# A change to a kernel

A Trainium2 kernel in raw Bass. Each change is traced through the code before it is run; then its result is given, and at the end why.

## The inputs

From the reference program:

~~~python
kernel_name = 'mk_metaformer_d1_conv_nchw2048_r4_ada68d'
_drawn_inputs = setup_inputs
def setup_inputs(seed: int=0):
    np.random.seed(seed)
    _w = jnp.asarray
    def _rec_inputs():
        import jax
        import jax.numpy as jnp
        _gk = jax.random.key(seed)
        x = -7.109e-05 + 0.9999 * jax.random.normal(jax.random.fold_in(_gk, 1), (8, 512, 16, 16), jnp.float32)
        return x
    x = _rec_inputs()
    def _L0_conv_setup():
        import jax, jax.numpy as jnp
        import numpy as np
        BN_EPS = 1e-05
        key = jax.random.key(seed)
        k1, k2 = jax.random.split(key)
        B, C, H, W = (8, 512, 16, 16)
        x = jax.random.normal(k1, (B, C, H, W), dtype=jnp.float32)
        cfc_w = jax.random.normal(k2, (C, 3), dtype=jnp.float32) * 0.1
        bn_w = jnp.ones((C,), dtype=jnp.float32)
        bn_b = jnp.zeros((C,), dtype=jnp.float32)
        return {'x': x, 'cfc_w': cfc_w, 'bn_w': bn_w, 'bn_b': bn_b}
    _L0_conv_all = _L0_conv_setup()
    _L0_conv_in = {k: v for k, v in _L0_conv_all.items() if k in ('cfc_w', 'bn_w', 'bn_b')}
    del _L0_conv_all
    def _L0_ffn_setup():
        import jax, jax.numpy as jnp
        import numpy as np
        def _glu(x, wg, wu, wd):
            return jax.nn.silu(x @ wg) * (x @ wu) @ wd
        key = jax.random.key(seed)
        ks = jax.random.split(key, 8)
        B, S, H, I, E = (4, 512, 512, 512, 8)
        s = 0.02
        return {'hidden_states': jax.random.normal(ks[0], (B, S, H), jnp.float32), 'router_w': jax.random.normal(ks[1], (E, H), jnp.float32) * s, 'w1': jax.random.normal(ks[2], (E, H, I), jnp.float32) * s, 'v1': jax.random.normal(ks[3], (E, H, I), jnp.float32) * s, 'w2': jax.random.normal(ks[4], (E, I, H), jnp.float32) * s, 'shared_gate': jax.random.normal(ks[5], (I, H), jnp.float32) * s, 'shared_up': jax.random.normal(ks[6], (I, H), jnp.float32) * s, 'shared_down': jax.random.normal(ks[7], (H, I), jnp.float32) * s}
    _L0_ffn_all = _L0_ffn_setup()
    _L0_ffn_in = {k: v for k, v in _L0_ffn_all.items() if k in ('router_w', 'w1', 'v1', 'w2', 'shared_gate', 'shared_up', 'shared_down')}
    del _L0_ffn_all
    return {'x': x, 'L0_conv_cfc_w': _L0_conv_in['cfc_w'], 'L0_conv_bn_w': _L0_conv_in['bn_w'], 'L0_conv_bn_b': _L0_conv_in['bn_b'], 'L0_ffn_router_w': _L0_ffn_in['router_w'], 'L0_ffn_w1': _L0_ffn_in['w1'], 'L0_ffn_v1': _L0_ffn_in['v1'], 'L0_ffn_w2': _L0_ffn_in['w2'], 'L0_ffn_shared_gate': _L0_ffn_in['shared_gate'], 'L0_ffn_shared_up': _L0_ffn_in['shared_up'], 'L0_ffn_shared_down': _L0_ffn_in['shared_down']}
def setup_inputs(seed=0):
    import zlib
    import numpy as np
    out = dict(_drawn_inputs(seed))
    spreads = {'L0_conv_bn_w': (1.0, 0.6), 'L0_conv_bn_b': (0.0, 0.522)}
    factors = {'L0_ffn_router_w': 2.829, 'L0_ffn_w1': 2.685}
    for name, (base, spread) in spreads.items():
        noise = np.random.default_rng([zlib.crc32(name.encode()), seed]).standard_normal(out[name].shape)
        drawn = base * np.exp(spread * noise) if base else spread * noise
        out[name] = jnp.asarray(drawn.astype(out[name].dtype))
    for name, factor in factors.items():
        out[name] = (out[name] * factor).astype(out[name].dtype)
    return out
~~~

## The kernel

This version passes the check below. Parts that the changes do not touch are left out, as marked.

~~~python
from contextlib import ExitStack
import concourse.bass as bass
from concourse import mybir
F32 = mybir.dt.float32
F32R = mybir.dt.float32r
BF16 = mybir.dt.bfloat16
I32 = mybir.dt.int32
U32 = mybir.dt.uint32
ALU = mybir.AluOpType
ACT = mybir.ActivationFunctionType
AX_X = mybir.AxisListType.X
ds = bass.ds
P = 128
# ... lines 14 to 16 left out
BIG = 2.0 ** 100
MEAN, STD, MAX = range(3)
GATE, UP, DOWN = range(3)
HI, LO = range(2)
RING = 4
SEARCH_FROM, SEARCH_TO = -24.0, 24.0
# ... lines 23 to 28 stand in the diff
FLAG_COL, COLS = 12, 16
def program(nc, B, x_tok, conv_par, router, weights, xn_d, z_d, out):
    T, C = x_tok.shape
    TPB = T // B
    NT = T // P
    KC = C // P
    E = router.shape[1] // KC
# ... lines 36 to 44 stand in the diff
        def ps(name, shape, dt=F32):
            return ctx.enter_context(nc.psum_tensor(name, shape, dt))
        def sem(name):
            return ctx.enter_context(nc.semaphore(name))
        x_sb = sb("x_sb", [P, NT, C])
        w_parts = sb("w_parts", [P, 2, 3, 2, KC, C], F32R)
        w_raw = sb("w_raw", [P, 3, KC, C])
        xT = sb("xT", [P, RING, 2, KC, P], F32R)
        tiles = sb("tiles", [P, RING, C])
        hidden = sb("hidden", [P, 2, C])
        hT = sb("hT", [P, 2, 2, KC, P], F32R)
        diag = sb("diag", [P, 2, C], F32R)
        scratch = sb("scratch", [P, 2176])
        xg = tiles
        zg = x_sb[:, 0:RING, :]
        ident = sb("ident", [P, P])
        ones = sb("ones", [P, P])
# ... lines 62 to 69 stand in the diff
        pidx = sb("pidx", [P, 2])
        tile_start = sb("tile_start", [P, NT])
# ... lines 72 to 79 stand in the diff
        bn_parts = sb("bn_parts", [P, 4, 6])
        tok_mv = sb("tok_mv", [P, NT, 2])
        tok_rstd = sb("tok_rstd", [P, NT])
        tok_shift = sb("tok_shift", [P, NT])
# ... lines 84 to 98 stand in the diff
        slotinfo = sb("slotinfo", [P, 3, NB])
        tokidx = sb("tokidx", [P, NB], U32)
        scatidx = sb("scatidx", [P, NB], U32)
        rtmp = tiles[:, :, :].rearrange("p a c -> p (a c)")
        tab = scratch[0:1, 1024:1024 + (NB + 1) * COLS].bitcast(I32).rearrange("p (b c) -> p b c", c=COLS)
        GU = ps("GU", [P, 4, C])
        th = ps("th", [P, C])
        tx = ps("tx", [P, C])
        yb = ps("yb", [P, C])
        mb = ps("mb", [P, C])
        x_in = [sem(f"x_in{b}") for b in range(B)]
        conv_in = sem("conv_in")
        router_in = sem("router_in")
        w_in = [sem(f"w_in{k}") for k in range(3)]
        whi = sem("whi")
        wlo = sem("wlo")
        dve_own = sem("dve_own")
        pool_own = sem("pool_own")
        iotas = sem("iotas")
        consts = sem("consts")
# ... lines 119 to 121 left out
        aT_ready = sem("aT_ready")
        bank_measured = sem("bank_measured")
# ... lines 124 to 139 stand in the diff
        diag_ready = sem("diag_ready")
        gates_spread = sem("gates_spread")
# ... lines 142 to 150 left out
        xn_out = [sem(f"xn_out{u}") for u in range(RING)]
        tx_done = sem("tx_done")
# ... lines 153 to 175 left out
        slots_ready = sem("slots_ready")
        tables = sem("tables")
        RANKS, COUNTS = slice(0, NT * E), slice(NT * E, NT * E + E)
        SLOTS = slice(COUNTS.stop, COUNTS.stop + FIELDS * NB)
        block = ctx.enter_context(nc.Block())
        def gu(parity, which):
            return GU[:, 2 * parity + which, :]
        def wset(q, k, part, kc):
# ... lines 184 to 189 stand in the diff
            return buf[:, ds(t, 1), :].rearrange("p a c -> p (a c)")
        def chosen_flat():
            at = 2 * NT * E + 2 * NT
            return rtmp[:, at:at + NT * E // 2].bitcast(BF16)
# ... lines 194 to 220 left out
        def _(sp):
            def load_w(q, k):
                src = weights[q, k] if isinstance(q, int) else weights[ds(q, 1), k, :, :].rearrange("a p n -> (a p) n")
                sp.dma_start(w_raw[:, k, :, :].rearrange("p k c -> p (k c)"), src).then_inc(w_in[k], 16)
            xv = x_tok.rearrange("(b t p) c -> b p t c", p=P, t=2)
            for b in range(B):
                sp.dma_start(x_sb[:, 2 * b:2 * b + 2, :], xv[b]).then_inc(x_in[b], 16)
            sp.dma_start(conv[:, :], conv_par).then_inc(conv_in, 16)
            sp.dma_start(router_w[:, :, :], router.rearrange("p (k e) -> p k e", k=KC)).then_inc(router_in, 16)
            for k in range(3):
                load_w(0, k)
            for k in range(3):
                sp.wait_ge(wlo, k + 1)
                load_w(1, k)
            def store_xn(t, u):
                sp.wait_ge(xn_ready, t + 1)
                sp.dma_start(xn_d[ds(t * P, P), :], tiles[:, u, :]).then_inc(xn_out[u], 16)
            def store_z(t):
                sp.wait_ge(y_used, t + 1)
# ... lines 240 to 246 stand in the diff
            for k in range(3):
                if k == DOWN:
                    for t in range(NT - RING, NT - 1):
                        store_z(t)
                sp.wait_ge(wlo, 3 + k + 1)
                load_w(2, k)
            store_z(NT - 1)
            with sp.Fori(3, NSETS) as q:
                for k in range(3):
                    sp.wait_ge(wlo, q * 3 + (k - 2))
                    load_w(q, k)
        @block.gpsimd
        def _(pool):
            n_own = [0]
            def own(ins):
                n_own[0] += 1
                ins.then_inc(pool_own, 1)
                pool.wait_ge(pool_own, n_own[0])
            pool.iota(iota_i[:, :], pattern=[[1, P]], base=0, channel_multiplier=0).then_inc(iotas, 1)
            pool.iota(pidx_i[:, :], pattern=[[0, 2]], base=0, channel_multiplier=1).then_inc(iotas, 1)
            pool.memset(powers[:, 0, :], -0.5).then_inc(consts, 1)
            pool.memset(powers[:, 1, :], 0.5).then_inc(consts, 1)
            pool.memset(powers[:, 2, :], -1.0).then_inc(consts, 1)
# ... lines 270 to 293 stand in the diff
                r, m = tok_rstd[:, 2 * b:2 * b + 2], tok_shift[:, 2 * b:2 * b + 2]
                pool.tensor_scalar(m, tok_mv[:, 2 * b:2 * b + 2, 0], -1.0, None, ALU.mult).then_inc(pool_own, 1)
                n_own[0] += 1
                own(pool.tensor_scalar(r, tok_mv[:, 2 * b:2 * b + 2, 1], LN_C_EPS, None, ALU.add))
                own(pool.tensor_tensor(r, r, powers[:, 0, 0:2], ALU.pow))
                pool.tensor_tensor(m, m, r, ALU.mult).then_inc(rstd_a, 1)
            def channel_std(b):
                pool.wait_ge(squares, 2 * (b + 1))
                own(pool.tensor_scalar(z[:, b, 2:4], z[:, b, 2:4], 1.0 / (TPB - 1), None, ALU.mult))
                pool.wait_ge(bank_measured, 2 * b + 1)
                own(pool.tensor_scalar(z[:, b, 0:2], stats[:, b, 0:2, STD], float(TPB) / (TPB - 1), None, ALU.mult))
                pool.tensor_tensor(stats[:, b, :, STD], z[:, b, :], powers[:, 1, 0:KC], ALU.pow).then_inc(std_done, 1)
            for b in range(B):
                token_rstd(b)
                if b >= 2:
                    channel_std(b - 2)
# ... lines 310 to 320 stand in the diff
                if not (isinstance(b, int) and b == 0):
                    pool.wait_ge(gates_spread, b * 2 + (part - 1))
                src = parts[:, b, :] if isinstance(b, int) else parts[:, ds(b, 1), :].rearrange("p a k -> p (a k)")
                pool.tensor_tensor(diag[:, part, :].rearrange("p (k c) -> p k c", k=KC),
                                   ident[:, :].unsqueeze(1).to_broadcast([P, KC, P]),
                                   src.unsqueeze(2).to_broadcast([P, KC, P]), ALU.mult).then_inc(diag_ready, 1)
            def rstd_tile(t, u):
                pool.wait_ge(stats_b, t + 1)
                r = x1_rstd[:, u:u + 1]
                pool.tensor_tensor(r, x1_mv[:, u, 1:2], eps[:, 0:1], ALU.add).then_inc(x1_eps, 1)
# ... lines 331 to 335 left out
            spread_diag(1, HI)
            spread_diag(1, LO)
            rstd_tile(0, 0)
            rstd_tile(1, 1)
            spread_diag(2, HI)
# ... lines 341 to 347 stand in the diff
                        for part in (HI, LO):
                            spread_diag(j * 2 + (3 + u // 2), part)
            split_lo(1, GATE)
# ... lines 351 to 368 left out
            for u in range(RING):
                pool.wait_ge(xn_out[u], 16 * (NT // RING))
            pool.wait_ge(tx_done, NT)
# ... lines 372 to 380 left out
            def fetch_x(b):
                pool.wait_ge(tx_done, NT + b - RING + 1)
# ... lines 383 to 406 left out
        def _(act):
            def split_hi(raw, hi):
                act.activation(hi, raw, ACT.Copy).then_inc(whi, 1)
            act.wait_ge(consts, N_CONSTS)
            act.activation(warm[:, 0:1], eps[:, 0:1], ACT.Sigmoid).then_inc(warmed, 1)
            def token_norm(b):
# ... lines 413 to 415 left out
                for t in (2 * b, 2 * b + 1):
                    act.activation(tiles[:, t % RING, :], x_sb[:, t, :], ACT.Identity, bias=tok_shift[:, t:t + 1],
                                   scale=tok_rstd[:, t:t + 1]).then_inc(a_ready, 1)
            def channel_squares(b):
                aT = GU[:, 2 * (b % 2) + 1, :].rearrange("p (k t) -> p k t", t=TPB)
                junk = scratch[:, P:P + 8 * TPB].rearrange("p (a i k t) -> p a i k t", a=2, i=2, k=2)
# ... lines 422 to 424 left out
                for k in range(2):
                    act.activation(junk[:, b % 2, 0, k, :], aT[:, k, :], ACT.Copy, scale=-1.0 / TPB,
                                   accum_out=neg_mean[:, b, k:k + 1]).then_inc(means, 1)
                act.wait_ge(means, 2 * (b + 1))
                for k in range(2):
                    act.activation(junk[:, b % 2, 1, k, :], aT[:, k, :], ACT.Square, bias=neg_mean[:, b, k:k + 1],
                                   accum_out=z[:, b, 2 + k:3 + k]).then_inc(squares, 1)
            token_norm(0)
            token_norm(1)
            for b in range(B):
# ... lines 435 to 465 stand in the diff
                act.wait_ge(tx_done, n + 1)
                act.activation(xT[:, slot, HI, :, :], tx[:, :].rearrange("p (k t) -> p k t", k=KC), ACT.Copy).then_inc(xhi, 1)
            def silu_gate(n, parity):
                act.wait_ge(g_done, n + 1)
                act.activation(hidden[:, parity, :], gu(parity, GATE), ACT.Silu).then_inc(silu, 1)
            def h_hi(n, parity):
                act.wait_ge(th_done, n + 1)
                act.activation(hT[:, parity, HI, :, :], th[:, :].rearrange("p (k t) -> p k t", k=KC), ACT.Copy).then_inc(hhi, 1)
            norm_a(0, 0)
            norm_a(1, 1)
            norm_a(2, 2)
            norm_a(3, 3)
            act.activation(warm[:, 1:2], eps[:, 0:1], ACT.Silu).then_inc(warmed, 1)
            x_hi(0, 0)
            x_hi(1, 1)
# ... lines 481 to 493 stand in the diff
            x_hi(NT, 0)
            h_hi(NT - 1, 1)
            silu_gate(NT, 0)
            x_hi(NT + 1, 1)
            for k in (GATE, UP):
                act.wait_ge(w_in[k], 16 * 3)
                act.wait_ge(u_done, NT)
                split_hi(w_raw[:, k, :, :], w_parts[:, 0, k, HI, :, :])
            def next_set(entries):
                other, first, loaded, _, *due = entries
                for k in range(3):
                    with act.If(due[k] > 0):
                        act.wait_ge(w_in[k], loaded)
                        act.wait_ge(y_done if k == DOWN else u_done, first + NT)
                        split_hi(w_raw[:, k, :, :], w_parts[:, ds(other, 1), k, HI, :, :].rearrange("p a k c -> p (a k) c"))
            def step(b, u, j, base):
# ... lines 510 to 514 left out
            def last(b, u, j, base):
# ... lines 516 to 520 left out
        def _(dve):
            n_own = [0]
            def note(ins):
                n_own[0] += 1
                ins.then_inc(dve_own, 1)
            def settle():
                dve.wait_ge(dve_own, n_own[0])
            def own(ins):
                note(ins)
                settle()
            dve.wait_ge(iotas, 2)
            dve.tensor_scalar(pidx_i[:, 1:2], pidx_i[:, 1:2], TPART - 1, None, ALU.bitwise_and).then_inc(dve_own, 1)
            n_own[0] += 1
            own(dve.tensor_copy(iota_f[:, :], iota_i[:, :]))
            own(dve.tensor_copy(pidx[:, :], pidx_i[:, :]))
# ... lines 536 to 547 stand in the diff
                    dve.wait_ge(x_in[tokens], 16)
                    for h in range(2):
                        note(dve.bn_stats(bn_parts[:, h, :], x_sb[:, 2 * tokens + h, :]))
                if channels is not None:
                    aT = GU[:, 2 * (channels % 2):2 * (channels % 2) + 2, :].rearrange("p a (h t) -> p a h t", t=TPB)
# ... lines 553 to 560 left out
                if channels is not None:
                    for k in range(2):
                        note(dve.bn_aggr(stats[:, channels, k, 0:2], bn_parts[:, 2 + k, :]))
                    dve.tensor_reduce(stats[:, channels, 0:2, MAX], aT[:, 0, :, :], AX_X, ALU.max).then_inc(bank_measured, 1)
                    dve.wait_ge(squares, 2 * (channels + 1))
                    dve.tensor_reduce(stats[:, channels, 2:4, MAX], aT[:, 1, :, :], AX_X, ALU.max).then_inc(bank_measured, 1)
                settle()
            for b in range(B + 2):
                measure(b if b < B else None, b - 2 if b >= 2 else None)
            dve.wait_ge(consts, N_CONSTS)
            note(dve.tensor_copy(ones_r[:, :], ones[:, :]))
# ... lines 572 to 621 stand in the diff
            own(dve.tensor_tensor(stats_tmp[:, :, :], stats_f, cw, ALU.mult))
            own(dve.tensor_reduce(z[:, :, :], stats_tmp[:, :, :].rearrange("p b (k s) -> p b k s", s=3), AX_X, ALU.add))
            bnw = conv[:, 3 * KC:4 * KC].unsqueeze(1).to_broadcast([P, B, KC])
            bnb = conv[:, 4 * KC:5 * KC].unsqueeze(1).to_broadcast([P, B, KC])
            own(dve.scalar_tensor_tensor(out=z[:, :, :], in0=z[:, :, :], scalar=-1.0 / (1.0 + BN_EPS) ** 0.5, in1=bnw, op0=ALU.mult, op1=ALU.mult))
            dve.tensor_tensor(z[:, :, :], z[:, :, :], bnb, ALU.subtract).then_inc(z_ready, 1)
            def gate_tile(t, u, batch):
# ... lines 629 to 631 left out
                dve.tensor_tensor(buf, buf, mb[:, :], ALU.mult).then_inc(gate_used, 1)
                dve.wait_ge(gate_used, t + 1)
                dve.tensor_tensor(xt, xt, buf, ALU.add).then_inc(x1_ready, 1)
# ... lines 635 to 640 left out
            def norm_tile(t, u):
                dve.wait_ge(rstd_b, t + 1)
                dve.tensor_scalar(tiles[:, u, :], tile_of(x_sb, t), x1_mv[:, u, 0:1], x1_rstd[:, u:u + 1], ALU.subtract, ALU.mult).then_inc(xn_ready, 1)
            def x_lo(n, slot):
                dve.wait_ge(xhi, n + 1)
                dve.tensor_tensor(xT[:, slot, LO, :, :], tx[:, :].rearrange("p (k t) -> p k t", k=KC),
                                  xT[:, slot, HI, :, :].bitcast(F32), ALU.subtract).then_inc(xlo, 1)
            def keep_logits(t, u):
                dve.wait_ge(logits, t + 1)
                dve.tensor_copy(logit_parts[:, t, :] if isinstance(t, int) else tile_of(logit_parts, t), th[:, 0:2 * E]).then_inc(logits_used, 1)
            def h_lo(n, parity):
                dve.wait_ge(hhi, n + 1)
                dve.tensor_tensor(hT[:, parity, LO, :, :], th[:, :].rearrange("p (k t) -> p k t", k=KC),
                                  hT[:, parity, HI, :, :].bitcast(F32), ALU.subtract).then_inc(hlo, 1)
            def gated(n, parity):
                dve.wait_ge(silu, n + 1)
                dve.wait_ge(u_done, n + 1)
                dve.tensor_tensor(hidden[:, parity, :], hidden[:, parity, :], gu(parity, UP), ALU.mult).then_inc(hid_ready, 1)
            def add_shared(t):
                dve.wait_ge(y_done, t + 1)
                xt = tile_of(x_sb, t)
                dve.tensor_tensor(xt, xt, yb[:, :], ALU.add).then_inc(y_used, 1)
# ... lines 663 to 674 left out
            keep_logits(1, 1)
            x_lo(3, 3)
# ... lines 677 to 683 stand in the diff
                    gate_tile(t, u, j * 2 + (2 + u // 2))
                    norm_tile(t, u)
# ... lines 686 to 690 left out
            def carve(space, at, *widths):
                cuts = [at + sum(widths[:i]) for i in range(len(widths) + 1)]
                return [space[:, i:j] for i, j in zip(cuts, cuts[1:])]
            def by_tile(v):
                return v.rearrange("p (t e) -> p t e", e=E)
# ... lines 696 to 702 stand in the diff
            field = field.bitcast(BF16).rearrange("p (t f) -> p t f", f=FIELDS)
            blk = blk.bitcast(BF16).rearrange("p (t b) -> p t b", b=NB)
            inblk, sel = slot_matrices()
            sel = sel.rearrange("p t (f b) -> p t f b", f=FIELDS)
            inT = [P, NT, E]
            def choose():
                dve.wait_ge(logits_used, NT)
                for u in range(RING):
                    dve.wait_ge(xn_out[u], 16 * (NT // RING))
                own(dve.tensor_tensor(L, logit_parts[:, :, 0:E], logit_parts[:, :, E:2 * E], ALU.add))
                own(dve.tensor_reduce(mx, L, AX_X, ALU.max))
                dve.tensor_scalar(route_w[:, :], mx, -1.0, None, ALU.mult).then_inc(w_ready, 1)
# ... lines 715 to 718 left out
                dve.tensor_tensor(chosen, best.unsqueeze(2).to_broadcast(inT), rev, ALU.is_equal).then_inc(chosen_ready, 1)
            def place():
# ... lines 721 to 735 left out
                dve.tensor_tensor(inblk, iota_f[:, :].unsqueeze(1).to_broadcast([P, NT, P]),
                                  slot_bj[:, 1, :].unsqueeze(2).to_broadcast([P, NT, P]), ALU.is_equal).then_inc(sel_ready, 1)
# ... lines 738 to 752 left out
            def slot_tables():
# ... lines 754 to 764 left out
                dve.tensor_tensor(wgt, wgt, S[:, 3, :], ALU.add).then_inc(slots_ready, 1)
# ... lines 766 to 781 left out
            def block_table():
# ... lines 783 to 802 left out
                note(dve.tensor_copy(tab[0:1, 0:NB, 0:TOTAL_COL + 1], ft[:, :, 0:TOTAL_COL + 1]))
                own(dve.tensor_copy(tab[0:1, 0:NB, OTHER_COL:FLAG_COL + 3], ft[:, :, OTHER_COL:FLAG_COL + 3]))
                dve.engine_nop().then_inc(tables, 1)
            def next_set(entries, ks):
# ... lines 807 to 813 stand in the diff
            def add_routed(n, b, u, count):
                dve.wait_ge(y_done, n + 1)
                dve.wait_ge(zg_in[u], count)
                dve.scalar_tensor_tensor(out=zg[:, u, :], in0=yb[:, :], scalar=slotinfo[:, 2, ds(b, 1)], in1=zg[:, u, :],
                                         op0=ALU.mult, op1=ALU.add).then_inc(y_used, 1)
# ... lines 819 to 839 left out
            def step(b, u, j, base):
# ... lines 841 to 847 left out
            def last(b, u, j, base):
# ... lines 849 to 854 left out
        def _(pe):
            pe.wait_ge(consts, N_CONSTS)
            for b in range(B):
                if b >= 2:
                    pe.wait_ge(bank_measured, 2 * (b - 1))
                    pe.wait_ge(squares, 2 * (b - 1))
                aT = GU[:, 2 * (b % 2):2 * (b % 2) + 2, :].rearrange("p a (h t) -> p (a h) t", t=TPB)
                for h in range(2):
                    t = 2 * b + h
                    pe.wait_ge(a_ready, t + 1)
# ... lines 865 to 882 stand in the diff
                for part in (HI, LO):
                    pe.wait_ge(diag_ready, b * 2 + (1 + part))
                    mm = pe.matmul(mb[:, :], ones_r[:, :], diag[:, part, :], start=(part == HI), stop=(part == LO))
                    mm.then_inc(gates_spread, 1)
            def transpose_x(n, src):
                if not (isinstance(n, int) and n == 0):
                    pe.wait_ge(xlo, n)
                for k in range(KC):
                    last = pe.transpose(tx[:, k * P:(k + 1) * P], src[:, k * P:(k + 1) * P], ident[:, :])
                last.then_inc(tx_done, 1)
            def transpose_h(n, parity):
                pe.wait_ge(hid_ready, n + 1)
                for k in range(KC):
                    last = pe.transpose(th[:, k * P:(k + 1) * P], hidden[:, parity, k * P:(k + 1) * P], ident[:, :])
                last.then_inc(th_done, 1)
            def product(dst, left, q, k):
                i = 0
                for kc in range(KC):
                    for lp, wp in ((HI, HI), (HI, LO), (LO, HI)):
                        last = pe.matmul(dst, left[:, lp, kc, :], wset(q, k, wp, kc), start=(i == 0), stop=(i == 3 * KC - 1))
                        i += 1
                return last
            def gate_product(n, slot, parity, q, before):
                pe.wait_ge(wlo, before + 1)
                pe.wait_ge(xlo, n + 1)
                product(gu(parity, GATE), xT[:, slot], q, GATE).then_inc(g_done, 1)
            def up_product(n, slot, parity, q, before):
                pe.wait_ge(wlo, before + 2)
                product(gu(parity, UP), xT[:, slot], q, UP).then_inc(u_done, 1)
            def down_product(n, parity, q, before):
                pe.wait_ge(wlo, before + 3)
                pe.wait_ge(hlo, n + 1)
                product(yb[:, :], hT[:, parity], q, DOWN).then_inc(y_done, 1)
            def route(t, slot):
# ... lines 917 to 919 left out
                for kc in range(KC):
                    for lp in (HI, LO):
                        last = pe.matmul(th[:, 0:2 * E], xT[:, slot, lp, kc, :], router_parts[:, kc, :, :].rearrange("p h e -> p (h e)"),
                                         start=(kc == 0 and lp == HI), stop=(kc == KC - 1 and lp == LO))
                last.then_inc(logits, 1)
# ... lines 925 to 936 left out
            prepare(3)
            up_product(0, 0, 0, 0, 0)
# ... lines 939 to 945 stand in the diff
                    pe.wait_ge(logits_used, n + RING)
                    transpose_h(n, u % 2)
                    up_product(n + 1, (u + 1) % RING, (u + 1) % 2, 0, 0)
                    pe.wait_ge(xn_ready, n + RING + 1)
                    transpose_x(n + RING, tiles[:, u, :])
# ... lines 951 to 954 left out
            def rank():
# ... lines 956 to 962 left out
                for i in range(NT):
                    last = pe.matmul(mb[:, COUNTS], ones_bf[:, :], oh[:, i * E:(i + 1) * E], start=(i == 0), stop=(i == NT - 1))
                last.then_inc(rank_done, 1)
            def fill_slots():
                inblk, sel = slot_matrices()
                pe.wait_ge(sel_ready, 1 + FIELDS)
                for i in range(NT):
                    last = pe.matmul(mb[:, SLOTS], inblk[:, i, :], sel[:, i, :], start=(i == 0), stop=(i == NT - 1))
                last.then_inc(slots_done, 1)
# ... lines 972 to 995 left out
            def step(b, u, j, base):
                n = b + NT
                ahead = (u + 2) % RING
# ... lines 999 to 1005 left out
            def last(b, u, j, base):
# ... lines 1007 to 1011 left out
def kernel(x, L0_conv_cfc_w, L0_conv_bn_w, L0_conv_bn_b, L0_ffn_router_w, L0_ffn_w1, L0_ffn_v1, L0_ffn_w2,
# ... lines 1013 to 1017 left out
    batch, chans, height, width = x.shape
    kc = chans // P
# ... lines 1020 to 1031 left out
    ins = [nc.dram_tensor(n, a.shape, F32, kind="ExternalInput").ap() for n, a in arrays.items()]
# ... lines 1033 to 1039 left out
~~~

## The check

Each version is built for the chip and then run in the instruction-level simulator with its race detector on. The run must end, and the outputs must be finite and agree with the reference within bounds. A version can fail by a data race, a semaphore race, a deadlock, NaN or inf, wrong values, a read of memory that it has not written, or a refusal by the build. The simulator fills memory that was never written with NaN and refuses most reads of bytes that still belong to an earlier tile.

## Change 1, to the kernel above

~~~diff
--- before.py
+++ after.py
@@ -23,6 +23,9 @@
 SEARCH_STEPS = 7
 N_CONSTS = 13
 FIELDS = 6
+TPART = 16
+BY_ACT = 768
+BY_COPY = 8
 SLOT_COL, READY_COL, SLOT2_COL, READY2_COL = range(4)
 TOTAL_COL = 4
 OTHER_COL, FIRST_COL, LOADED_COL, BEFORE_COL = range(8, 12)
@@ -36,9 +39,8 @@
     NSETS = weights.shape[0]
     NB = -(-(NT + E - 1) // RING) * RING
     NV = 3 * C
-    TPART = P // B
     SURE = (NT - 1) // RING * RING
-    assert C == 512 and KC == 4 and TPB == 2 * P and NSETS == E + 1 and E == 8
+    assert TPART * B == P and C == 512 and KC == 4 and TPB == 2 * P and NSETS == E + 1 and E == 8
     with ExitStack() as ctx:
         def sb(name, shape, dt=F32):
             return ctx.enter_context(nc.sbuf_tensor(name, shape, dt))
@@ -62,8 +64,8 @@
         ones_r = sb("ones_r", [P, P], F32R)
         ones_bf = sb("ones_bf", [P, P], BF16)
         upper = sb("upper", [P, P], BF16)
-        same_batch = sb("same_batch", [P, B, TPART])
-        batch_pick = sb("batch_pick", [P, B])
+        same_batch = sb("same_batch", [P, B, TPART], BF16)
+        others = hidden[:, 0, 0:P].rearrange("p (b r) -> p b r", b=B)
         iota_f = sb("iota_f", [P, P])
         iota_i = scratch[:, 0:P].bitcast(I32)
         pidx_i = sb("pidx_i", [P, 2], I32)
@@ -72,8 +74,7 @@
         rev8 = sb("rev8", [P, E])
         powers = sb("powers", [P, 4, B * KC])
         eps = sb("eps", [P, 1])
-        room = sb("room", [P, 1])
-        steps = sb("steps", [P, 2, SEARCH_STEPS])
+        steps = sb("steps", [P, SEARCH_STEPS])
         conv = sb("conv", [P, KC * 5])
         router_w = sb("router_w", [P, KC, E])
         router_parts = sb("router_parts", [P, KC, 2, E], F32R)
@@ -84,15 +85,17 @@
         x1_mv = sb("x1_mv", [P, RING, 2])
         x1_rstd = sb("x1_rstd", [P, RING])
         neg_mean = sb("neg_mean", [P, B, KC // 2])
-        stats = sb("stats", [P, B, KC, 3])
-        count_junk = xT[:, :, :, :, :].rearrange("p r i k t -> p (r i k t)")[:, 0:NV]
+        stats_rows = sb("stats_rows", [P, B, TPART])
+        stats_f = stats_rows[:, :, 0:KC * 3]
+        stats = stats_f.rearrange("p b (k s) -> p b k s", s=3)
         stats_tmp = tiles[:, 3, 0:B * KC * 3].rearrange("p (b s) -> p b s", b=B)
         z = sb("z", [P, B, KC])
         gates_hi = sb("gates_hi", [P, B + 1, KC], F32R)
         gates = sb("gates", [P, B + 1, KC])
         search = sb("search", [P, 16])
-        sign_sum = sb("sign_sum", [P, 2])
-        med_diag = sb("med_diag", [P, B])
+        sign_sum = sb("sign_sum", [P, 1])
+        counts_bf = sb("counts_bf", [P, 2], BF16)
+        slice_junk = hidden[:, 1, 0:2 * P].rearrange("p (a c) -> p a c", a=2)
         warm = sb("warm", [P, 2])
         logit_parts = sb("logit_parts", [P, NT, 2 * E])
         route_w = sb("route_w", [P, NT])
@@ -124,16 +127,20 @@
         means = sem("means")
         squares = sem("squares")
         std_done = sem("std_done")
+        means_kept = sem("means_kept")
         spread_ready = sem("spread_ready")
+        spread_act = sem("spread_act")
         v_ready = sem("v_ready")
         thr_ready = sem("thr_ready")
-        pen_ready = sem("pen_ready")
-        v1_counted = sem("v1_counted")
         sign_summed = sem("sign_summed")
-        signs = sem("signs")
         below = sem("below")
         n_below = sem("n_below")
-        med_diag_ready = sem("med_diag_ready")
+        least_ready = sem("least_ready")
+        least_spread = sem("least_spread")
+        v1_counted = sem("v1_counted")
+        n_upto_v1 = sem("n_upto_v1")
+        median_ready = sem("median_ready")
+        whi_first = sem("whi_first")
         medians_ready = sem("medians_ready")
         z_ready = sem("z_ready")
         g_ready = sem("g_ready")
@@ -184,6 +191,10 @@
             if isinstance(q, int):
                 return w_parts[:, q, k, part, kc, :]
             return w_parts[:, ds(q, 1), k, part, kc, :].rearrange("p a c -> p (a c)")
+        def stats_columns(of, to):
+            return stats_rows[:, :, of:to].rearrange("p b s -> p s b").unsqueeze(3).to_broadcast([P, to - of, B, TPART])
+        def spread_rows(of, to):
+            return scratch[:, of * P:to * P].rearrange("p (s b r) -> p s b r", s=to - of, b=B)
         def tile_of(buf, t):
             if isinstance(t, int):
                 return buf[:, t, :]
@@ -240,7 +251,7 @@
                 sp.dma_start(z_d[ds(t * P, P), :], tile_of(x_sb, t)).then_inc(z_out, 16)
             for t in range(RING):
                 store_xn(t, t)
-            with sp.Fori(0, NT // RING - 1) as j:
+            for j in range(NT // RING - 1):
                 for u in range(RING):
                     store_xn(j * RING + (RING + u), u)
                     store_z(j * RING + u)
@@ -270,24 +281,25 @@
             pool.memset(powers[:, 3, :], 2.718281828459045).then_inc(consts, 1)
             pool.memset(eps[:, :], LN_T_EPS).then_inc(consts, 1)
             pool.memset(ones[:, :], 1.0).then_inc(consts, 1)
-            pool.memset(room[:, :], NV // 2 - 0.5 - C / 2).then_inc(consts, 1)
+            pool.memset(stats_rows[:, :, KC * 3:TPART], BIG).then_inc(consts, 1)
             pool.memset(ones_bf[:, :], 1.0).then_inc(consts, 1)
             pool.memset(gates[:, B, :], 0.0).then_inc(consts, 1)
             pool.memset(ident[:, :], 0.0).then_inc(pool_own, 1)
-            pool.memset(batch_pick[:, :], 0.0).then_inc(pool_own, 1)
+            pool.memset(others[:, :, :], 0.0).then_inc(pool_own, 1)
             pool.memset(same_batch[:, :, :], 1.0).then_inc(pool_own, 1)
             n_own[0] = 3
             own(pool.memset(upper[:, :], 1.0))
             pool.affine_select(out=ident[:, :], in_=ident[:, :], compare_op=ALU.not_equal, fill=1.0, base=0,
                                pattern=[[-1, P]], channel_multiplier=1).then_inc(consts, 1)
-            pool.affine_select(out=batch_pick[:, :], in_=batch_pick[:, :], compare_op=ALU.not_equal, fill=1.0, base=0,
-                               pattern=[[-TPART, B]], channel_multiplier=1).then_inc(consts, 1)
             pool.affine_select(out=upper[:, :], in_=upper[:, :], compare_op=ALU.is_gt, fill=0.0, base=0,
                                pattern=[[1, P]], channel_multiplier=-1).then_inc(consts, 1)
-            own(pool.affine_select(out=same_batch[:, :, :], in_=same_batch[:, :, :], compare_op=ALU.is_ge, fill=0.0, base=0,
-                                   pattern=[[-TPART, B], [0, TPART]], channel_multiplier=1))
-            pool.affine_select(out=same_batch[:, :, :], in_=same_batch[:, :, :], compare_op=ALU.is_ge, fill=0.0,
-                               base=TPART - 1, pattern=[[TPART, B], [0, TPART]], channel_multiplier=-1).then_inc(consts, 1)
+            def in_batch(compare, fill, base, step, tile):
+                return pool.affine_select(out=tile[:, :, :], in_=tile[:, :, :], compare_op=compare, fill=fill, base=base,
+                                          pattern=[[step, B], [0, TPART]], channel_multiplier=-1 if step > 0 else 1)
+            own(in_batch(ALU.is_ge, 0.0, 0, -TPART, same_batch))
+            in_batch(ALU.is_ge, 0.0, TPART - 1, TPART, same_batch).then_inc(consts, 1)
+            own(in_batch(ALU.is_ge, BIG, 0, -TPART, others))
+            in_batch(ALU.is_ge, BIG, TPART - 1, TPART, others).then_inc(consts, 1)
             pool.wait_ge(consts, N_CONSTS)
             def token_rstd(b):
                 pool.wait_ge(stats_a, b + 1)
@@ -310,11 +322,15 @@
             channel_std(B - 2)
             channel_std(B - 1)
             def split_lo(q, k):
-                pool.wait_ge(whi, 3 * q + k + 1)
+                pool.wait_ge(whi, 3 * (q - 1) + k + 1)
                 pool.tensor_tensor(w_parts[:, q % 2, k, LO, :, :], w_raw[:, k, :, :], w_parts[:, q % 2, k, HI, :, :].bitcast(F32),
                                    ALU.subtract).then_inc(wlo, 1)
             for k in range(3):
-                split_lo(0, k)
+                for kc in range(KC):
+                    pool.wait_ge(whi_first, k * KC + kc + 1)
+                    low = pool.tensor_tensor(w_parts[:, 0, k, LO, kc, :], w_raw[:, k, kc, :],
+                                             w_parts[:, 0, k, HI, kc, :].bitcast(F32), ALU.subtract)
+                low.then_inc(wlo, 1)
             pool.wait_ge(g_ready, 2)
             def spread_diag(b, part):
                 parts = gates_hi[:, :, :].bitcast(F32) if part == HI else gates
@@ -341,7 +357,7 @@
             spread_diag(2, LO)
             rstd_tile(2, 2)
             rstd_tile(3, 3)
-            with pool.Fori(0, NT // RING - 1) as j:
+            for j in range(NT // RING - 1):
                 for u in range(RING):
                     rstd_tile(j * RING + (RING + u), u)
                     if u % 2 == 1:
@@ -435,31 +451,34 @@
                 channel_squares(b)
                 if b + 2 < B:
                     token_norm(b + 2)
-            def first_hi(q, k):
-                act.wait_ge(w_in[k], 16 * (q + 1))
-                split_hi(w_raw[:, k, :, :], w_parts[:, q, k, HI, :, :])
+            def first_hi(c):
+                k, kc = divmod(c, KC)
+                if kc == 0:
+                    act.wait_ge(w_in[k], 16)
+                act.activation(w_parts[:, 0, k, HI, kc, :], w_raw[:, k, kc, :], ACT.Copy).then_inc(whi_first, 1)
+            act.wait_ge(means_kept, 1)
+            act.wait_ge(std_done, B)
+            act.wait_ge(bank_measured, 2 * B)
+            act.activation(spread_rows(BY_COPY, KC * 3), stats_columns(BY_COPY, KC * 3), ACT.Copy).then_inc(spread_act, 1)
+            sign_junk = scratch[:, P:P + BY_ACT]
+            V_act = GU[:, 0:3, :].rearrange("p a c -> p (a c)")[:, NV - BY_ACT:NV]
+            act.wait_ge(v_ready, 1)
             for i in range(SEARCH_STEPS):
                 act.wait_ge(thr_ready, i + 1)
-                act.activation(tiles[:, 3, :], GU[:, 2, :], ACT.Sign, bias=search[:, 3:4], scale=-1.0,
+                act.activation(sign_junk, V_act, ACT.Sign, bias=search[:, 3:4], scale=-1.0,
                                accum_out=sign_sum[:, 0:1]).then_inc(sign_summed, 1)
-                act.wait_ge(sign_summed, i + 1)
-                act.activation(sign_sum[:, 1:2], sign_sum[:, 0:1], ACT.Identity, bias=room[:, 0:1], scale=-0.5).then_inc(signs, 1)
-                if i < 3:
-                    first_hi(0, i)
-            for k in range(2):
-                first_hi(1, k)
-            act.wait_ge(pen_ready, 2)
-            act.activation(count_junk, scratch[:, 0:NV], ACT.Copy, scale=1.0 / BIG, accum_out=search[:, 5:6]).then_inc(v1_counted, 1)
-            first_hi(1, DOWN)
+                first_hi(i)
+            for c in range(SEARCH_STEPS, 3 * KC):
+                first_hi(c)
             act.wait_ge(z_ready, 1)
             act.activation(gates[:, 0:B, :], z[:, :, :], ACT.Sigmoid, scale=-1.0).then_inc(g_ready, 1)
             act.wait_ge(g_ready, 1)
             act.activation(gates_hi[:, :, :], gates[:, :, :], ACT.Copy).then_inc(g_ready, 1)
             def norm_a(t, u):
                 act.wait_ge(z_ready, 1)
-                if not isinstance(t, int):
-                    act.wait_ge(xn_out[u], (t - u) * 4)
-                    act.wait_ge(tx_done, t - 3)
+                if t >= RING:
+                    act.wait_ge(xn_out[u], 16 * (t // RING))
+                    act.wait_ge(tx_done, t - RING + 1)
                 bias, scale = (v[:, t:t + 1] if isinstance(t, int) else v[:, ds(t, 1)] for v in (tok_shift, tok_rstd))
                 act.activation(tiles[:, u, :], tile_of(x_sb, t), ACT.Identity, bias=bias, scale=scale).then_inc(a_again, 1)
             def x_hi(n, slot):
@@ -481,13 +500,16 @@
             x_hi(2, 2)
             silu_gate(0, 0)
             x_hi(3, 3)
-            with act.Fori(0, NT // RING - 1) as j:
-                for u in range(RING):
-                    n = j * RING + u
-                    norm_a(n + RING, u)
-                    h_hi(n, u % 2)
-                    silu_gate(n + 1, (u + 1) % 2)
-                    x_hi(n + RING, u)
+            for n in range(NT - RING):
+                u = n % RING
+                norm_a(n + RING, u)
+                h_hi(n, u % 2)
+                silu_gate(n + 1, (u + 1) % 2)
+                x_hi(n + RING, u)
+                if n in (2, 4, 6):
+                    k = n // 2 - 1
+                    act.wait_ge(w_in[k], 16 * 2)
+                    split_hi(w_raw[:, k, :, :], w_parts[:, 1, k, HI, :, :])
             for n in range(NT - RING, NT - 1):
                 h_hi(n, n % 2)
                 silu_gate(n + 1, (n + 1) % 2)
@@ -536,12 +558,9 @@
             dve.tensor_scalar(tile_start[:, :], iota_f[:, 0:NT], float(P), None, ALU.mult).then_inc(dve_own, 1)
             dve.tensor_scalar(rev8[:, :], iota_f[:, 0:E], -1.0, float(E), ALU.mult, ALU.add).then_inc(dve_own, 1)
             n_own[0] += 2
-            width = SEARCH_TO - SEARCH_FROM
-            for i in range(SEARCH_STEPS):
-                step = width / (TPART + 1) ** (i + 1)
-                dve.memset(steps[:, 0, i:i + 1], step).then_inc(dve_own, 1)
-                dve.tensor_scalar(steps[:, 1, i:i + 1], pidx[:, 1:2], 1.0, step, ALU.add, ALU.mult).then_inc(dve_own, 1)
-                n_own[0] += 2
+            step_of = [(SEARCH_TO - SEARCH_FROM) / (TPART + 1) ** (i + 1) for i in range(SEARCH_STEPS)]
+            for i, step in enumerate(step_of):
+                note(dve.tensor_scalar(steps[:, i:i + 1], pidx[:, 1:2], 1.0, step, ALU.add, ALU.mult))
             own(dve.memset(search[:, 0:1], SEARCH_FROM))
             def measure(tokens, channels):
                 if tokens is not None:
@@ -572,50 +591,54 @@
             dve.wait_ge(router_in, 16)
             own(dve.tensor_copy(router_parts[:, :, HI, :], router_w[:, :, :]))
             dve.tensor_tensor(router_parts[:, :, LO, :], router_w[:, :, :], router_parts[:, :, HI, :].bitcast(F32), ALU.subtract).then_inc(router_ready, 1)
-            spread_in = scratch[:, 0:NV].rearrange("p (s b r) -> p s b r", s=KC * 3, b=B)
             dve.wait_ge(means, 2 * B)
-            own(dve.tensor_scalar(stats[:, :, 2:4, MEAN], neg_mean[:, :, :], -1.0, None, ALU.mult))
-            dve.wait_ge(bank_measured, 2 * B)
+            dve.tensor_scalar(stats[:, :, 2:4, MEAN], neg_mean[:, :, :], -1.0, None, ALU.mult).then_inc(means_kept, 1)
             dve.wait_ge(std_done, B)
-            stats_f = stats[:, :, :, :].rearrange("p b k s -> p b (k s)")
-            dve.tensor_copy(spread_in, stats_f.rearrange("p b s -> p s b").unsqueeze(3).to_broadcast([P, KC * 3, B, TPART])).then_inc(spread_ready, 1)
-            V = GU[:, 0:3, :].rearrange("p a c -> p (a c)")
+            dve.wait_ge(means_kept, 1)
+            dve.tensor_copy(spread_rows(0, BY_COPY), stats_columns(0, BY_COPY)).then_inc(spread_ready, 1)
+            low, cnt, thr, v1, m2, cand, ahead = (search[:, i:i + 1] for i in (0, 1, 3, 4, 6, 7, 8))
+            by_dve = NV - BY_ACT
+            V_dve = GU[:, 0:3, :].rearrange("p a c -> p (a c)")[:, 0:by_dve]
+            junk = tiles[:, 0:3, :].rearrange("p a c -> p (a c)")[:, 0:by_dve]
+            dve.tensor_scalar(thr, low, steps[:, 0:1], None, ALU.add).then_inc(thr_ready, 1)
             dve.wait_ge(v_ready, 1)
-            low, cnt, ind, thr, v1, c1, m2, cand, ahead = (search[:, i:i + 1] for i in range(9))
-            junk = tiles[:, 0:3, :].rearrange("p a c -> p (a c)")
-            V2 = GU[:, 0:2, :].rearrange("p a c -> p (a c)")
-            junk2 = tiles[:, 0:2, :].rearrange("p a c -> p (a c)")
-            dve.tensor_tensor(thr, low, steps[:, 1, 0:1], ALU.add).then_inc(thr_ready, 1)
             dve.wait_ge(thr_ready, 1)
             for i in range(SEARCH_STEPS):
-                own(dve.tensor_scalar(junk2, V2, thr, 0.0, ALU.is_le, ALU.add, accum_out=cnt))
+                own(dve.tensor_scalar(junk, V_dve, thr, float((BY_ACT + 1 - NV) / 2), ALU.is_le, ALU.add, accum_out=cnt))
+                dve.wait_ge(sign_summed, i + 1)
+                dve.tensor_scalar(counts_bf[:, 0:1], cnt, -2.0, sign_sum[:, 0:1], ALU.mult, ALU.is_gt).then_inc(below, 1)
+                if i:
+                    own(dve.scalar_tensor_tensor(out=low, in0=yb[:, i - 1:i], scalar=step_of[i - 1], in1=low, op0=ALU.mult, op1=ALU.add))
                 if i + 1 < SEARCH_STEPS:
-                    note(dve.tensor_tensor(ahead, low, steps[:, 1, i + 1:i + 2], ALU.add))
-                dve.wait_ge(signs, i + 1)
-                dve.tensor_tensor(ind, cnt, sign_sum[:, 1:2], ALU.is_lt).then_inc(below, 1)
-                settle()
-                dve.wait_ge(n_below, i + 1)
-                if i + 1 < SEARCH_STEPS:
-                    dve.scalar_tensor_tensor(out=thr, in0=yb[:, 0:1], scalar=steps[:, 0, i:i + 1], in1=ahead, op0=ALU.mult,
+                    own(dve.tensor_scalar(ahead, low, steps[:, i + 1:i + 2], None, ALU.add))
+                    dve.wait_ge(n_below, i + 1)
+                    dve.scalar_tensor_tensor(out=thr, in0=yb[:, i:i + 1], scalar=step_of[i], in1=ahead, op0=ALU.mult,
                                              op1=ALU.add).then_inc(thr_ready, 1)
                     dve.wait_ge(thr_ready, i + 2)
-                own(dve.scalar_tensor_tensor(out=low, in0=yb[:, 0:1], scalar=steps[:, 0, i:i + 1], in1=low, op0=ALU.mult, op1=ALU.add))
-            pen = scratch[:, 0:NV]
-            def least(outside, bound, least):
-                dve.tensor_scalar(pen, V, bound, BIG, outside, ALU.mult).then_inc(pen_ready, 1)
-                dve.wait_ge(pen_ready, 1 if bound is low else 2)
-                own(dve.tensor_tensor_reduce(junk, V, pen, 1.0, 3e38, ALU.add, ALU.min, least))
-            least(ALU.is_lt, low, v1)
-            least(ALU.is_le, v1, m2)
+            dve.wait_ge(n_below, SEARCH_STEPS)
+            own(dve.scalar_tensor_tensor(out=low, in0=yb[:, SEARCH_STEPS - 1:SEARCH_STEPS], scalar=step_of[-1], in1=low,
+                                         op0=ALU.mult, op1=ALU.add))
+            slices = GU[:, 3, 0:P]
+            pen, folded = slice_junk[:, 0, :], slice_junk[:, 1, :]
+            others_f = hidden[:, 0, 0:P]
+            def least_of_batch(n, least, mine):
+                dve.tensor_tensor_reduce(folded, slices, pen, 1.0, 3e38, ALU.add, ALU.min, mine).then_inc(least_ready, 1)
+                dve.wait_ge(least_spread, n)
+                own(dve.tensor_tensor_reduce(folded, tx[:, (n - 1) * P:n * P], others_f, 1.0, 3e38, ALU.add, ALU.min, least))
+            own(dve.tensor_scalar(pen, slices, low, BIG, ALU.is_lt, ALU.mult))
+            least_of_batch(1, v1, search[:, 9:10])
+            dve.tensor_scalar(pen, slices, v1, 0.0, ALU.is_le, ALU.add, accum_out=counts_bf[:, 1:2]).then_inc(v1_counted, 1)
             dve.wait_ge(v1_counted, 1)
-            own(dve.tensor_scalar(cand, c1, NV // 2 + 0.5, BIG, ALU.is_lt, ALU.mult))
-            own(dve.tensor_tensor(cand, cand, v1, ALU.add))
-            own(dve.tensor_tensor(m2, m2, cand, ALU.min))
-            own(dve.tensor_tensor(m2, m2, v1, ALU.add))
-            dve.tensor_scalar(med_diag[:, :], batch_pick[:, :], m2, 0.5, ALU.mult, ALU.mult).then_inc(med_diag_ready, 1)
+            own(dve.tensor_scalar(pen, pen, BIG, None, ALU.mult))
+            least_of_batch(2, m2, search[:, 10:11])
+            dve.wait_ge(n_upto_v1, 1)
+            own(dve.tensor_scalar(cand, yb[:, 8:9], NV // 2 + 0.5, BIG, ALU.is_lt, ALU.mult))
+            own(dve.tensor_scalar(cand, cand, v1, m2, ALU.add, ALU.min))
+            dve.tensor_scalar(cand, cand, v1, 0.5, ALU.add, ALU.mult).then_inc(median_ready, 1)
             dve.wait_ge(medians_ready, 1)
             cw = conv[:, 0:KC * 3].unsqueeze(1).to_broadcast([P, B, KC * 3])
-            own(dve.tensor_tensor(stats_tmp[:, :, :], stats_f, yb[:, 8:8 + B].unsqueeze(2).to_broadcast([P, B, KC * 3]), ALU.subtract))
+            medians = tx[:, 2 * P:3 * P].rearrange("p (b r) -> p b r", b=B)[:, :, 0:1]
+            own(dve.tensor_tensor(stats_tmp[:, :, :], stats_f, medians.to_broadcast([P, B, KC * 3]), ALU.subtract))
             own(dve.tensor_tensor(stats_f, stats_tmp[:, :, :], stats_tmp[:, :, :], ALU.mult))
             own(dve.tensor_tensor(stats_f, stats_f, stats_tmp[:, :, :], ALU.mult))
             dve.wait_ge(conv_in, 16)
@@ -677,7 +700,7 @@
             gated(0, 0)
             keep_logits(2, 2)
             keep_logits(3, 3)
-            with dve.Fori(0, NT // RING - 1) as j:
+            for j in range(NT // RING - 1):
                 for u in range(RING):
                     n = j * RING + u
                     t = n + RING
@@ -696,7 +719,7 @@
             TE = NT * E
             L, score, mx, best, chosen, rank, first_slot, cmp, slot, slot_i, slot_bj, field, wrest, blk = carve(
                 rtmp, 0, TE, TE, NT, NT, TE // 2, TE, E, TE, NT, 2 * NT, 2 * NT, NT * FIELDS // 2, NT, NT * NB // 2)
-            nblk, end, first = carve(stats[:, :, :, :].rearrange("p b k s -> p (b k s)"), 0, E, E, E)
+            nblk, end, first = carve(stats_rows[:, :, :].rearrange("p b r -> p (b r)"), 0, E, E, E)
             L, score, rank, chosen = (by_tile(v) for v in (L, score, rank, chosen.bitcast(BF16)))
             cmp = cmp.rearrange("p (e t) -> p e t", e=E)
             slot_i, slot_bj = (v.rearrange("p (a t) -> p a t", a=2) for v in (slot_i.bitcast(I32), slot_bj))
@@ -807,7 +830,7 @@
                 other, _, _, before, *due = entries
                 for k in ks:
                     with dve.If(due[k] > 0):
-                        dve.wait_ge(whi, before + (k + 4))
+                        dve.wait_ge(whi, before + (k + 1))
                         dve.wait_ge(wlo, before + (k + 3))
                         lo, hi = (w_parts[:, ds(other, 1), k, part, :, :].rearrange("p a k c -> p (a k) c") for part in (LO, HI))
                         dve.tensor_tensor(lo, w_raw[:, k, :, :], hi.bitcast(F32), ALU.subtract).then_inc(wlo, 1)
@@ -865,18 +888,31 @@
                     for k in range(KC):
                         last = pe.transpose(aT[:, k, h * P:(h + 1) * P], tiles[:, t % RING, k * P:(k + 1) * P], ident[:, :])
                 last.then_inc(aT_ready, 1)
-            spread_in = scratch[:, 0:NV].rearrange("p (s r) -> p s r", s=KC * 3)
-            pe.wait_ge(spread_ready, 1)
+            pe.wait_ge(means_kept, 1)
+            pe.wait_ge(std_done, B)
             pe.wait_ge(bank_measured, 2 * B)
             V = GU[:, 0:3, :].rearrange("p a c -> p (a c)")
             for s in range(KC * 3):
-                last = pe.transpose(V[:, s * P:(s + 1) * P], spread_in[:, s, :], ident[:, :])
-            last.then_inc(v_ready, 1)
+                if s == 0:
+                    pe.wait_ge(spread_ready, 1)
+                if s == BY_COPY:
+                    pe.wait_ge(spread_act, 1)
+                pe.transpose(V[:, s * P:(s + 1) * P], scratch[:, s * P:(s + 1) * P], ident[:, :])
+            pe.transpose(GU[:, 3, 0:P], stats_rows[:, :, :].rearrange("p b r -> p (b r)"), ident[:, :]).then_inc(v_ready, 1)
+            mates = same_batch[:, :, :].rearrange("p b r -> p (b r)")
             for i in range(SEARCH_STEPS):
                 pe.wait_ge(below, i + 1)
-                pe.matmul(yb[:, 0:1], same_batch[:, :, :].rearrange("p b r -> p (b r)"), search[:, 2:3], start=True, stop=True).then_inc(n_below, 1)
-            pe.wait_ge(med_diag_ready, 1)
-            pe.matmul(yb[:, 8:8 + B], ones[:, :], med_diag[:, :], start=True, stop=True).then_inc(medians_ready, 1)
+                pe.matmul(yb[:, i:i + 1], mates, counts_bf[:, 0:1], start=True, stop=True).then_inc(n_below, 1)
+            def to_all(to, column):
+                return pe.transpose(tx[:, to * P:(to + 1) * P], search[:, column:column + 1].to_broadcast([P, P]), ident[:, :])
+            pe.wait_ge(least_ready, 1)
+            to_all(0, 9).then_inc(least_spread, 1)
+            pe.wait_ge(v1_counted, 1)
+            pe.matmul(yb[:, 8:9], mates, counts_bf[:, 1:2], start=True, stop=True).then_inc(n_upto_v1, 1)
+            pe.wait_ge(least_ready, 2)
+            to_all(1, 10).then_inc(least_spread, 1)
+            pe.wait_ge(median_ready, 1)
+            to_all(2, 7).then_inc(medians_ready, 1)
             def spread_gate(b):
                 if not (isinstance(b, int) and b == 0):
                     pe.wait_ge(gate_used, 2 * b if isinstance(b, int) else b * 2)
@@ -939,7 +975,7 @@
             route(2, 2)
             spread_gate(2)
             route(3, 3)
-            with pe.Fori(0, NT // RING - 1) as j:
+            for j in range(NT // RING - 1):
                 for u in range(RING):
                     n = j * RING + u
                     gate_product(n + 1, (u + 1) % RING, (u + 1) % 2, 0, 0)
~~~

### Trace

1. Hunks in order.
- Constants `TPART = 16`, `BY_ACT = 768`, `BY_COPY = 8`; the assert gains `TPART * B == P`.
- `same_batch` becomes BF16; `batch_pick`, `room`, `med_diag` go; `others` is `hidden[:, 0, 0:P]`; `steps` is 2-D.
- `stats` becomes a view of `stats_rows` [P, 8, 16]; new `counts_bf` (BF16) and `slice_junk` in `hidden[:, 1]`.
- New semaphores: `means_kept`, `spread_act`, `least_ready`, `least_spread`, `n_upto_v1`, `median_ready`, `whi_first`.
- Helpers `stats_columns`, `spread_rows` (`scratch`).
- Five `Fori` loops become Python loops.
- Pool constants: pad columns set to `BIG`, `others` mask.
- Pool: set 0 is split per `kc` on `whi_first`; `whi` waits drop by 3.
- ACT: copies spread rows 8 to 11, counts `V_act`; set 1 splitting moves into the tile loop; `norm_a` waits are rewritten.
- DVE: new search and median; `carve` over `stats_rows`; `next_set` wait on `whi`.
- PE: an extra transpose into `GU[:, 3]`, BF16 matmuls into `yb[:, i]`, broadcast transposes into `tx`.

2. Is `N_CONSTS = 13` still met? Four `powers`, `eps`, `ones`, `stats_rows`, `ones_bf`, `gates` give 9; `ident`, `upper`, `same_batch`, `others` give 13. `n_own[0] = 3` still follows three `pool_own` increments. The count agrees.

3. SBUF space. The large tensors are unchanged. Per partition: `same_batch` -256 B, `batch_pick` -32, `room` -4, `steps` -28, `med_diag` -32, `sign_sum` -4, `stats` +128, `counts_bf` +4. The net is -224 B, so space shrinks.

4. Weight counters. ACT issues `first_hi(0..6)` in the search and `first_hi(7..11)` after it, so `whi_first` reaches 12. Pool waits `k * KC + kc + 1`: 1 for the first piece, 6 for k=1, kc=1, 12 for the last. `wlo` rises once per k, on the last of four subtractions; each writes a disjoint `kc`, and each Q7 core keeps to its own partitions. Set 1: n=2, 4, 6 give k=0, 1, 2 and `whi` 1, 2, 3; `split_lo(1, GATE)` waits `3*0+0+1 = 1`. DVE `next_set` moves from `k + 4` to `k + 1`, the same shift of 3. `w_in[k] >= 32` needs only `wlo >= k + 1`, which Pool gives before `g_ready`. The other `split_lo` calls are in lines left out. No cycle appears in the printed waits.

5. Unrolled loops. `norm_a(4, 0)` waits `xn_out[0] >= 16` and `tx_done >= 1`; the old form gave `(4-0)*4 = 16` and `4-3 = 1`. At t=15, u=3: 48 and 12 in both forms. `spread_diag`, `spread_gate` and `transpose_x` skip their wait only for index 0. The heads of `gate_tile`, `route` and `prepare` are left out.

6. `scratch` and `stats_rows`. The squares' junk spans columns 128 to 2176. `std_done = 8` follows Pool's `squares >= 16`, and both the DVE copy (columns 0 to 1024) and the ACT copy (1024 to 1536) wait for it. DVE dropped `wait_ge(bank_measured, 2 * B)`. Its copy reads MAX columns 2 and 5, written by the first `tensor_reduce`; `channel_std(b)` waits `bank_measured >= 2b + 1`, so `std_done` covers them. Columns 8 and 11 belong to the ACT copy, which waits `bank_measured >= 16`. `sign_junk` (128 to 896) is written after `v_ready`, carried by the last transpose, and matmuls complete in program order. Pad columns 12 to 15 are set before `consts`. Every read has an ordered writer.

7. PSUM banks in the search. One `GU` row is 512 fp32, one 2 KiB bank. `V_dve` is columns 0 to 768: row 0 and the first half of row 1. `V_act` is `[NV - BY_ACT:NV]`, columns 768 to 1536: the second half of row 1 and row 2. Trip 0: both engines pass `v_ready >= 1` and `thr_ready >= 1`, then read all 128 partitions. DVE's `wait_ge(sign_summed, i + 1)` stands after its own count, and ACT waits on nothing that follows it. Trips 3 and 6 are alike. The old split gave rows 0 and 1 to DVE and row 2 to ACT. The Trainium skill, "PSUM — Partial Sum Buffer", states that a ScalarE read and a VectorE read of one bank and quadrant collide even on disjoint columns. Row 1 is shared unordered on all seven trips.

8. `yb` in the search. Trip 1: DVE increments `below` to 2, then reads `yb[:, 0:1]` to update `low`. PE passes `below >= 2` and writes `yb[:, 1:2]`. DVE's `wait_ge(n_below, 2)` comes later. A PE write and a DVE read meet unordered in one bank on trips 1 to 6: a second conflict. The final update waits `n_below >= 7` and is safe.

9. Median tail. `tx` block 0 is written after `least_ready >= 1` and read after `least_spread >= 1`; block 1 is written after `least_ready >= 2`, which follows the `own` of that read. `yb[:, 8:9]` is written after `v1_counted` and read after `n_upto_v1`. Block 2 is guarded by `median_ready` and `medians_ready`. `others` is written under `consts`, which DVE has awaited. Each `tensor_tensor_reduce` takes one PSUM tensor input. These accesses are ordered.

10. Values. Mark when `-2*cnt > sign_sum`, with `cnt = le - 383.5` if the second scalar seeds the sum, and `sign_sum = 2*le' - 768` without ties: `le + le' < 767.5`, the old bound `NV // 2 - 0.5`. The per-partition count of `slices` is at most 128, exact in BF16. The arithmetic is consistent.

11. Operand legality. The new matmuls pair BF16 `mates` with BF16 `counts_bf` into fp32 `yb`. `counts_bf[:, 1:2]` starts at a 2-byte offset, its element size. On the zero-step input of `to_all`, `search[:, column:column + 1].to_broadcast([P, P])`, the Trainium skill does not say. One line stands apart: `dve.tensor_scalar(pen, slices, v1, 0.0, ALU.is_le, ALU.add, accum_out=counts_bf[:, 1:2])`, with `counts_bf = sb("counts_bf", [P, 2], BF16)`. It sums 128 terms with `ALU.add` into a 2-byte destination. Every printed `accum_out` of the earlier version (`cnt`, `neg_mean`, `z`, `sign_sum`, `search`) is fp32, and the diff adds no allowance for lower precision. Low-precision accumulation is a named ground for refusal at build, and this line is such an accumulation, whatever the exactness of the count. The lines of `kernel` that create `nc` are partly left out.

12. Weighing. Two faults are found. The bank conflicts of steps 7 and 8 are unordered on every schedule, but arise only when the kernel runs, first at search trip 0 on `GU` row 1. The BF16 accumulator of step 11 is met while the DVE program is built, before any instruction runs, so it ranks first. The forecast is a refusal by the build; should that line be accepted, the version is expected to fail by the PSUM bank conflict, a close second. A pass is unlikely.

Verdict before the run: the build refuses it (chance of passing: 5 in 100).

### Result

The version failed with a data race.

~~~text
PsumBankConflict: PSUM bank conflict (core 0): DVE READ(GU) and the earlier Activation READ(GU) both use PSUM bank 1, partitions 0-31, and nothing orders them: the earlier instruction is Activation instruction #51 and engine DVE is only synchronized with Activation instructions through #50.
Prior Instruction I-1007 : ACT Activation wait:S[thr_ready]>=1 out=[dt.float32@scratch_set+128:[[2176, 128], [1, 768]], dt.float32@sign_sum_set:[[1, 128], [1, 1]]] in=[dt.float32@GU_set+768:[[2048, 128], [1, 768]], dt.float32@search_set+3:[[16, 128], [1, 1]], -1, 0] func=ActivationFunctionType.Sign  update:S[sign_summed]++1
Current Instruction I-2633 : DVE TensorScalarPtr wait:S[thr_ready]>=1 out=[dt.float32@tiles_set:[[2048, 128], [1, 768]], dt.float32@search_set+1:[[16, 128], [1, 1]]] in=[dt.float32@GU_set:[[2048, 128], [1, 768]], dt.float32@search_set+3:[[16, 128], [1, 1]], -383.5] op0=AluOpType.is_le reverse0=False op1=AluOpType.add reverse1=False apply_transpose=False is_tensor_scalar_addr=False is_scalar_tensor_tensor=False is_tensor_tensor_scan=False negate_second_output=False  update:S[dve_own]++1
~~~

## Trying a fix

Step 7 found this fault. `V_act` starts at `GU_set+768` and `V_dve` spans `GU_set` columns 0 to 768, so both touch bank 1. Activation #51 is the first `Sign` pass, while DVE is synchronized only through #50. Step 8's DVE read of `yb` beside PE's write is mended too.

~~~diff
--- before.py
+++ after.py
@@ -462,5 +462,5 @@
             act.activation(spread_rows(BY_COPY, KC * 3), stats_columns(BY_COPY, KC * 3), ACT.Copy).then_inc(spread_act, 1)
             sign_junk = scratch[:, P:P + BY_ACT]
-            V_act = GU[:, 0:3, :].rearrange("p a c -> p (a c)")[:, NV - BY_ACT:NV]
+            V_act = GU[:, 2:4, :].rearrange("p a c -> p (a c)")[:, 0:BY_ACT]
             act.wait_ge(v_ready, 1)
             for i in range(SEARCH_STEPS):
@@ -606,8 +606,8 @@
             for i in range(SEARCH_STEPS):
                 own(dve.tensor_scalar(junk, V_dve, thr, float((BY_ACT + 1 - NV) / 2), ALU.is_le, ALU.add, accum_out=cnt))
+                if i:
+                    own(dve.scalar_tensor_tensor(out=low, in0=yb[:, i - 1:i], scalar=step_of[i - 1], in1=low, op0=ALU.mult, op1=ALU.add))
                 dve.wait_ge(sign_summed, i + 1)
                 dve.tensor_scalar(counts_bf[:, 0:1], cnt, -2.0, sign_sum[:, 0:1], ALU.mult, ALU.is_gt).then_inc(below, 1)
-                if i:
-                    own(dve.scalar_tensor_tensor(out=low, in0=yb[:, i - 1:i], scalar=step_of[i - 1], in1=low, op0=ALU.mult, op1=ALU.add))
                 if i + 1 < SEARCH_STEPS:
                     own(dve.tensor_scalar(ahead, low, steps[:, i + 1:i + 2], None, ALU.add))
@@ -619,5 +619,5 @@
             own(dve.scalar_tensor_tensor(out=low, in0=yb[:, SEARCH_STEPS - 1:SEARCH_STEPS], scalar=step_of[-1], in1=low,
                                          op0=ALU.mult, op1=ALU.add))
-            slices = GU[:, 3, 0:P]
+            slices = GU[:, 3, 2 * P:3 * P]
             pen, folded = slice_junk[:, 0, :], slice_junk[:, 1, :]
             others_f = hidden[:, 0, 0:P]
@@ -892,12 +892,13 @@
             pe.wait_ge(std_done, B)
             pe.wait_ge(bank_measured, 2 * B)
-            V = GU[:, 0:3, :].rearrange("p a c -> p (a c)")
+            V = GU[:, :, :].rearrange("p a c -> p (a c)")
             for s in range(KC * 3):
+                at = s * P if s * P < NV - BY_ACT else 2 * C + s * P - (NV - BY_ACT)
                 if s == 0:
                     pe.wait_ge(spread_ready, 1)
                 if s == BY_COPY:
                     pe.wait_ge(spread_act, 1)
-                pe.transpose(V[:, s * P:(s + 1) * P], scratch[:, s * P:(s + 1) * P], ident[:, :])
-            pe.transpose(GU[:, 3, 0:P], stats_rows[:, :, :].rearrange("p b r -> p (b r)"), ident[:, :]).then_inc(v_ready, 1)
+                pe.transpose(V[:, at:at + P], scratch[:, s * P:(s + 1) * P], ident[:, :])
+            pe.transpose(GU[:, 3, 2 * P:3 * P], stats_rows[:, :, :].rearrange("p b r -> p (b r)"), ident[:, :]).then_inc(v_ready, 1)
             mates = same_batch[:, :, :].rearrange("p b r -> p (b r)")
             for i in range(SEARCH_STEPS):
~~~

The 768/768 split stays, with DVE in `GU` banks 0 and 1 and ACT in banks 2 and 3. The slices occupy bank 3, columns 256 to 384, and are read only after the last `sign_summed`. The `low` update now completes before `below` lets PE write `yb`; `n_below` from the previous trip guards its input. Counts and space totals stay. The remaining risk is a later hidden fault: the broadcast transposes, the BF16 accumulator, or counters in left-out lines. Chance of passing: 77 in 100.

The patched version passed the check.

The run confirms that the reported conflict is gone and no other fault shows in the simulator; the version was not run on a chip. The relocation cures `GU` bank 1 and keeps the 768/768 split. The reordered `low` update closes the `yb` conflict of step 8, but gives up its overlap with PE's matmul on trips 1 to 6. No run tested that hunk alone, so its need is derived, not proven.

## Why change 1 failed

The deciding rule comes from the Trainium skill, "PSUM — Partial Sum Buffer": two engines may not use one bank and quadrant at once, even for reads of disjoint columns. Before the change a row boundary protected these reads: `GU[:, 0:2, :]` for DVE, `GU[:, 2, :]` for ACT.

A chip could be harmed too: by the same page, where the two accesses meet in time, a collision raises `PSUM_COLLISION` and colliding readers mostly get wrong data.

The trace in hindsight. Step 7 found the reported fault with correct numbers: "Row 1 is shared unordered on all seven trips". Steps 11 and 12 then displaced it.

Step 11 said of `accum_out=counts_bf[:, 1:2]` that "this line is such an accumulation, whatever the exactness of the count". It assumed that the builder refuses a BF16 `accum_out` on a DVE `tensor_scalar`. It rested on the fp32 outputs of the earlier version and the bare claim of "a named ground for refusal at build", which the printed check does not name. Step 10 had already shown the count, at most 128, exact in BF16.

Step 12 wrote that it "ranks first", placing a guess about the builder above a conflict derived from printed slices and a stated rule. The build accepted the line, and the patched version passed with it unchanged.

The space sum of step 3 (-224 B) and the column indices of step 6 recount correctly.

To carry over. When a change moves the split of a PSUM tensor between two engines, divide each slice's fp32 column bounds by 512 and check that no two engines use one bank in the same 32-partition quadrant without a wait that orders them. Rank a conflict so derived above a build refusal for which no rule can be quoted.
